# A change to a kernel

A Trainium2 kernel in raw Bass. Each change is traced through the code before it is run; then its result is given, and at the end why.

## The inputs

From the reference program:

~~~python
kernel_name = 'mk_flamingo_gated_d2_seqx_r8_b06e83'
~~~

The reference program's inputs, by name, type and shape:

~~~text
x: float32 [8, 256, 128]
ctx_1024: float32 [8, 512, 128]
g_xattn: float32 [2]
g_ffn: float32 [2]
L0_xattn_Wq: float32 [128, 128]
L0_xattn_bq: float32 [128]
L0_xattn_Wk: float32 [128, 128]
L0_xattn_bk: float32 [128]
L0_xattn_Wv: float32 [128, 128]
L0_xattn_bv: float32 [128]
L0_xattn_Wo: float32 [128, 128]
L0_xattn_bo: float32 [128]
L0_ffn_gate_w: float32 [8, 128]
L0_ffn_gate_b: float32 [8]
L0_ffn_w1: float32 [8, 512, 128]
L0_ffn_b1: float32 [8, 512]
L0_ffn_w2: float32 [8, 128, 512]
L0_ffn_b2: float32 [8, 128]
L1_xattn_sa_wq: float32 [128, 128]
L1_xattn_sa_bq: float32 [128]
L1_xattn_sa_wk: float32 [128, 128]
L1_xattn_sa_bk: float32 [128]
L1_xattn_sa_wv: float32 [128, 128]
L1_xattn_sa_bv: float32 [128]
L1_xattn_ln1_g: float32 [128]
L1_xattn_ln1_b: float32 [128]
L1_xattn_ca_wq: float32 [128, 128]
L1_xattn_ca_bq: float32 [128]
L1_xattn_ca_wk: float32 [128, 128]
L1_xattn_ca_bk: float32 [128]
L1_xattn_ca_wv: float32 [128, 128]
L1_xattn_ca_bv: float32 [128]
L1_xattn_ln2_g: float32 [128]
L1_xattn_ln2_b: float32 [128]
L1_xattn_fc1_w: float32 [128, 512]
L1_xattn_fc1_b: float32 [512]
L1_xattn_fc2_w: float32 [512, 128]
L1_xattn_fc2_b: float32 [128]
L1_xattn_ln3_g: float32 [128]
L1_xattn_ln3_b: float32 [128]
L1_ffn_g1: float32 [128]
L1_ffn_g2: float32 [128]
L1_ffn_wq: float32 [128, 128]
L1_ffn_wk: float32 [128, 32]
L1_ffn_wv: float32 [128, 32]
L1_ffn_wo: float32 [128, 128]
L1_ffn_gate: float32 [128, 4]
L1_ffn_w1: float32 [4, 128, 384]
L1_ffn_w2: float32 [4, 384, 128]
L1_ffn_w3: float32 [4, 128, 384]
~~~

## The kernel

This version passes the check below. Parts that the changes do not touch are left out, as marked.

~~~python
from contextlib import ExitStack
import numpy as np
import concourse.bass as bass
import concourse.mybir as mybir
from concourse.alu_op_type import AluOpType as ALU
F32 = mybir.dt.float32
BF16 = mybir.dt.bfloat16
ACT = mybir.ActivationFunctionType
AX = mybir.AxisListType
P = 128
D = 128
B = 8
SQ = 256
QT = SQ // P
SC = 512
# ... lines 16 to 22 left out
NG = HEADS // GH
VW = 32
SCALE = float(HD) ** -0.5
RING = 8
# ... lines 27 to 29 left out
HALF = B // 2
GT = HALF * QT
TILE = 256
NT = HALF * SQ // TILE + E0 - 1
WRING = 4
WCOLS = 2 * H0 + H0 // P + D
E1, H1 = 4, 384
T1 = H1 // P
HF = 512
BLK = 512
NBLK = B * SQ // BLK
BT = BLK // P
EPS = 1e-5
EPS_RMS = 1.1920928955078125e-07
class Att:
# ... lines 45 to 47 left out
        self.slots = HEADS * self.kt * SQ // 1024
# ... lines 49 to 51 left out
        self.avs = self.kt // 2
    def units(self, s):
        return 1 if self.rope and s % self.gs else 2
ATTS = [
    Att("att0", SC, False, False, True, "gate"),
# ... lines 57 to 59 left out
]
N = len(ATTS) * B
RUNS = [(0, N)]
def att(n):
    return ATTS[n // B]
# ... lines 65 to 71 stand in the diff
    if n < B and n % HALF == HALF - 1:
        return {4: [("ctx", n, 0)], 5: [("ctx", n, 1)], 6: [("aT", n, None)], 7: [("proj", n, None)],
                9: [("apply", n, None)], 10: [("nT", n, None)]}
    it = {6: [("ctx", n, 0)], 7: [("ctx", n, 1)], 15: [("nT", n, None)]}
    if a.wo:
        it[8] = [("aT", n, None)]
        it[11] = [("proj", n, None)]
        it[14] = [("apply", n, None)]
    else:
        it[8] = [("resid", n, None)]
        it[12] = [("apply", n, None)]
# ... lines 83 to 90 left out
def s_plan(lo, hi):
    plan = {(n, s): [] for n in range(lo, hi) for s in range(att(n).slots)}
    plan[None] = []
    for n in range(lo, hi):
        a = att(n)
        for t in range(a.slots):
            at = t - a.lead
# ... lines 98 to 101 left out
            else:
                p = att(n - 1)
                if p.slots < a.slots:
                    at = p.slots - p.lead + t * p.lead // a.lead
                elif p.slots > a.slots:
                    at = p.slots - 7 + t
                else:
                    at = p.slots + at
                plan[(n - 1, at)].append((n, t))
    return plan
def ffn_items():
    it = {}
    def put(n, p, *steps):
        it.setdefault((n, p), []).extend(steps)
    for i in range(NBLK):
# ... lines 117 to 126 left out
        put(n + 1, 2, ("f.gate", i, None))
        put(n + 1, 3, ("f.stat", i, 1))
        put(n + 1, 4, ("f.store", i, 0))
        put(n + 1, 5, ("f.again", i, None))
        put(n + 1, 6, ("f.stat", i, 2))
        put(n + 1, 7, ("f.store", i, 1))
        put(n + 1, 8, ("f.rms", i, None))
        put(n + 1, 10, ("f.gain1", i, None))
        put(n + 1, 11, ("f.nT", i, None))
# ... lines 136 to 142 stand in the diff
    return it
def tile_pace(g):
    per = 16 // att(HALF * g + HALF + TILES_AT // 16).slots
    return per, per
def moe0_items():
    it = {}
    def put(n, p, *steps):
        it.setdefault((n + p // 16, p % 16), []).extend(steps)
    for b in range(B):
        if b % HALF < HALF - 1:
            for p, kind in ((3, "m0.gate"), (6, "m0.choose"), (9, "m0.rank")):
                put(b + 2, p, (kind, b, None))
    for g in range(B // HALF):
        last = HALF * g + HALF - 1
        n = last + 1
        for p, kind in ((11, "m0.gate"), (12, "m0.choose"), (13, "m0.rank")):
# ... lines 159 to 165 left out
        per, rate = tile_pace(g)
# ... lines 167 to 185 left out
def tile_items():
    it = {}
    for g in range(B // HALF):
        per, rate = tile_pace(g)
        n = HALF * g + HALF
        for x in range((NT - 1) // rate + 3):
            steps = []
            for lag, kind in ((2, "m0.down"), (1, "m0.h"), (0, "m0.xT")):
                tiles = range(rate * (x - lag), rate * (x - lag) + rate)
                steps += [(kind, g, k) for k in tiles if 0 <= k < NT]
# ... lines 196 to 207 stand in the diff
WEIGHTS_AT = B + HALF - 1
def body(n, plan):
    a = att(n)
    lo, hi = run_of(n)
    items = {p: [] for p in range(16)}
    def put(p, *steps):
        items[p] += list(steps)
# ... lines 215 to 238 left out
        for p, st in post_items(n - 1).items():
# ... lines 240 to 251 left out
    for p in range(16):
        put(p, *MOE0_ITEMS.get((n, p), ()))
        put(p, *FFN_ITEMS.get((n, p), ()))
    out = []
    per = 16 // a.slots
    for s in range(a.slots):
        ahead = [(m, t, u) for m, t in plan[(n, s)] for u in range(att(m).units(t))]
        units = [s_units(*x) for x in ahead]
        if s >= a.gs:
            units += [[("AV", n, (s // a.gs - 1, x))] for x in range(a.avs) if (x + 1) * a.gs // a.avs - 1 == s % a.gs]
# ... lines 262 to 276 stand in the diff
    rest = chunks[1:]
    if not units:
        units = [[]]
    last, gaps = len(units) - 1, max(1, len(rest) - 1)
    out = list(chunks[0])
    for k, unit in enumerate(units):
        out += unit
        for i, chunk in enumerate(rest):
# ... lines 285 to 287 left out
def project(n):
    steps = [("q", n, None), ("qsplit", n, None), ("k", n, None), ("ksplit", n, 0)]
# ... lines 290 to 292 left out
def start_steps(plan):
    out = [("loadx", 0, None), ("loadin", 0, None), ("loadx", 1, None), ("loadin", 1, None)]
    out += [("xstat", 0, None), ("xapply", 0, None), ("xstat", 1, None), ("xT", 0, None)] + project(0)
    out += [("qstore", 0, None), ("kstore", 0, None)] + [("loadqk", 0, hf) for hf in range(QUARTERS)]
    out += [("xapply", 1, None), ("xT", 1, None), ("v", 0, None)] + project(1)
    out += [("loadx", 2, None)]
    for k, (n, s) in enumerate(plan[None]):
        for u in range(2):
            out += s_units(n, s, u)
        if k == att(0).gs:
# ... lines 303 to 346 stand in the diff
        plan = s_plan(lo, hi)
        out += start_steps(plan)
        for n in range(lo, hi):
            out += body(n, plan)
    return out + moe1_steps()
STEPS = all_steps()
def count(kinds, last=lambda st: True):
    at = {}
    for st in STEPS:
        if st[0] in kinds and last(st):
            at[st] = len(at)
    return at
# ... lines 359 to 366 stand in the diff
    return GROUP[("AV", n, (g, att(n).avs - 1))]
def heads_done(n, h):
    return slot(n, h // att(n).hps - 1) + 1
def ring_users():
    user = {}
    for st, c in RING_AT.items():
        if st[0] == "E":
            g = st[2] // att(st[1]).gs
            user[c] = ("av", group(st[1], g) + 1)
# ... lines 376 to 382 stand in the diff
IN_PER = {"att0": 16, "att1": 0, "att2": 32, "att3": 16}
OUT_PER = {"att0": 16, "att1": 32, "att2": 32, "att3": 32}
def in_count(n):
    return sum(IN_PER[att(m).name] for m in range(n % 2, n + 1, 2))
def out_count(n):
    return sum(OUT_PER[att(m).name] for m in range(n % 2, n + 1, 2))
def program(nc, dram, outs):
    es = ExitStack()
    with es:
        def sb(name, shape, dt=F32):
            return es.enter_context(nc.sbuf_tensor(name, shape, dt))
        def sem(name):
            return es.enter_context(nc.semaphore(name))
        def scratch(name, shape, dt=F32):
            return nc.dram_tensor(name, shape, dt, kind="Internal").ap()
        T = B * SQ
        feat = {n: scratch(f"feat_{n}", (P, T)) for n in ("att2", "ffn", "att3", "moe1")}
# ... lines 400 to 412 left out
        def block_rows(name, i):
            return rows[name][i * BLK:(i + 1) * BLK, :].rearrange("(t p) d -> p t d", p=P)
        e_ps = es.enter_context(nc.psum_tensor("e_ps", [P, 2, 1024], F32))
        s_ps = es.enter_context(nc.psum_tensor("s_ps", [P, 2, 512], F32))
        av_ps = es.enter_context(nc.psum_tensor("av_ps", [P, 512], F32))
        misc = es.enter_context(nc.psum_tensor("misc", [P, 512], F32))
        ident = sb("ident", [P, P])
# ... lines 420 to 443 left out
        w3_1 = wbig[:, E1 * H1:2 * E1 * H1].rearrange("p (e h) -> p e h", e=E1)
        w2_1 = wbig[:, 2 * E1 * H1:3 * E1 * H1].rearrange("p (e t d) -> p e t d", e=E1, t=H1 // P)
# ... lines 446 to 451 left out
        gw1 = sb("gw1", [P, E1])
# ... lines 453 to 458 left out
        prob = sb("prob", [P, RING, 1024])
        OT = sb("OT", [P, 2, NG, SQ])
# ... lines 461 to 464 left out
        qk = sb("qk", [P, 3 * SC])
# ... lines 466 to 475 left out
        att_o = sb("att_o", [P, QT, D])
        aT = sb("aT", [P, SQ])
        res = sb("res", [P, 2, QT, D])
        newres = sb("newres", [P, 2, QT, D])
        normed = sb("normed", [P, 2, QT, D])
        nT = sb("nT", [P, SQ])
        tmp = sb("tmp", [P, 512])
        mask_f = tmp[:, 0:2 * P].rearrange("p (a b) -> p a b", a=2)
        def norm_set(name, t):
            return {"stats": sb(f"{name}_stats", [P, t, 6]), "mv": sb(f"{name}_mv", [P, t, 2]),
# ... lines 486 to 492 stand in the diff
        xs_T = FB[:, 1, :].rearrange("p (a c) -> p a c", a=2)
        ys_out = FB[:, 3, :].rearrange("p (a t d) -> p a t d", a=2, t=QT)
# ... lines 495 to 506 stand in the diff
        lg4 = sb("lg4", [P, BT, E0])
        oh1 = sb("oh1", [P, BT, E0])
        comb = sb("comb", [P, NBLK, BT, E1])
        mx = sb("mx", [P, BT])
# ... lines 511 to 517 stand in the diff
        m0c = sb("m0c", [P, 1 + HALF + NT + E0 * E0 + P])
        pcol, steps_of, tile_no = m0c[:, 0:1], m0c[:, 1:1 + HALF], m0c[:, 1 + HALF:1 + HALF + NT]
        at = 1 + HALF + NT
        tri8 = m0c[:, at:at + E0 * E0].rearrange("p (f e) -> p f e", f=E0)
        below_f = m0c[:, at + E0 * E0:at + E0 * E0 + P]
# ... lines 523 to 548 left out
        out_stored = [sem("out_stored0"), sem("out_stored1")]
        s_filled = sem("s_filled")
        s_drained = sem("s_drained")
        e_filled = sem("e_filled")
        e_drained = sem("e_drained")
        av_filled = sem("av_filled")
        av_drained = sem("av_drained")
        misc_filled = sem("misc_filled")
        misc_drained = sem("misc_drained")
# ... lines 558 to 576 left out
        m0_xin = [sem("m0_xin0"), sem("m0_xin1")]
        m0_ystored = [sem("m0_ystored0"), sem("m0_ystored1")]
        y_back = [sem("y_back0"), sem("y_back1")]
        f_loaded = sem("f_loaded")
# ... lines 581 to 594 stand in the diff
        VECS = 16
        LATE = 16 * 8
        W1 = 16 * (2 + 3 * E1)
        Y_EVEN, Y_ODD = (NT + 1) // 2, NT // 2
        def wait_drained(eng, st):
            eng.wait_ge(misc_drained, MISC[st] + 1)
# ... lines 601 to 608 left out
        def _(sp):
            def first(dst, src):
# ... lines 611 to 613 left out
            def step(kind, n, arg):
                if kind in ("loadx", "loadin", "qstore", "kstore", "loadqk", "maxT", "loadres", "nT", "weights", "xstore"):
                    att_step(kind, n, arg)
                elif kind == "m0.xload":
                    if arg == 0:
                        sp.wait_ge(m0_sent, 16 * GT * (n + 1))
                    if m0_tile(n, arg):
                        prev = (n, arg - 2) if arg >= 2 else (n - 1, NT - 1 if (NT - 1) % 2 == arg else NT - 2)
                        sp.wait_ge(misc_filled, MISC[("m0.xT",) + prev] + 1)
# ... lines 623 to 628 left out
                elif kind == "f.load":
                    for m in (2 * B + 2 * n, 2 * B + 2 * n + 1):
                        sp.wait_ge(out_stored[m % 2], out_count(m))
                        sp.wait_ge(x_stored[m % 2], 16 * (B // 2))
                    if n:
                        sp.wait_ge(f_stored, 48 * n)
                    sp.dma_start(f_x, feat["ffn"][:, n * BLK:(n + 1) * BLK]).then_inc(f_loaded, 16)
                    sp.dma_start(f_res, block_rows("y2", n)).then_inc(f_loaded, 16)
                    sp.dma_start(f_res2, block_rows("x2", n)).then_inc(f_loaded, 16)
                elif kind == "f.store":
                    if arg == 0:
                        sp.wait_ge(f_stats, f_stat(n, 1))
                        sp.dma_start(block_rows("x3", n), f_res2).then_inc(f_stored, 16)
                    elif arg == 1:
                        sp.wait_ge(f_stats, f_stat(n, 2))
                        sp.dma_start(block_rows("z4", n), f_res).then_inc(f_stored, 16)
# ... lines 645 to 672 stand in the diff
                    if arg == 0:
                        sp.wait_ge(misc_filled, MISC[("m0.down", B // HALF - 1, NT - 1)] + 1)
                        sp.dma_start(fc1[:, :], dram["fc1"]).then_inc(w1_loaded, 16)
                    elif arg == 1:
                        sp.dma_start(fc2[:, :, :], dram["fc2"]).then_inc(w1_loaded, 16)
                    else:
                        k = arg - 2
                        dst, src = ((w1_1, "w1_1"), (w3_1, "w3_1"), (w2_1, "w2_1"))[k // E1]
                        sp.dma_start(dst[:, k % E1], dram[src][:, k % E1]).then_inc(w1_loaded, 16)
                elif kind == "loadx":
# ... lines 683 to 686 left out
                    if n >= B:
                        sp.wait_ge(out_stored[par], out_count(b))
# ... lines 689 to 693 left out
                elif kind == "loadin":
                    if n >= 2:
                        sp.wait_ge(misc_filled, MISC[("v", n - 2, None)] + 1)
                    if a.name == "att2":
                        sp.wait_ge(out_stored[par], out_count(n - B))
                    elif a.name == "att3":
                        sp.wait_ge(f_stored, 48 * (b // 2 + 1))
# ... lines 701 to 719 left out
                elif kind == "loadqk":
                    if n >= 2:
# ... lines 722 to 724 left out
                        sp.wait_ge(e_filled, done)
# ... lines 726 to 741 left out
                elif kind == "nT":
# ... lines 743 to 746 left out
                    sp.dma_start(batch_rows(RES[a.name][1], b), own[:, par, :, :]).then_inc(out_stored[par], 16)
                    if a.name in NEXT:
                        dst = feat[NEXT[a.name]].rearrange("p (b c) -> b p c", c=SQ)
                        sp.dma_start(dst[b], nT[:, :]).then_inc(out_stored[par], 16)
# ... lines 751 to 777 left out
            sp.wait_ge(m1_stored[0], 16 * NBLK // 2)
            sp.wait_ge(m1_stored[1], 16 * NBLK // 2)
        @block.gpsimd
        def _(po):
# ... lines 782 to 790 left out
            def split(src, parts, r, c0, c1, sem_in, need):
                po.wait_ge(sem_in, need)
# ... lines 793 to 809 left out
            def step(kind, n, arg):
# ... lines 811 to 820 left out
                elif kind == "maxsplit":
# ... lines 822 to 824 left out
                    po.wait_ge(s_drained, UNIT[("S", n, (last_slot, a.units(last_slot) - 1))] + 1)
# ... lines 826 to 841 left out
                elif kind in ("resid", "proj"):
                    po.wait_ge(rstd_ready, n)
                    po.wait_ge(stats_ready, n + 1)
                    rsqrt(LA, QT, att(n).tail == "rms").then_inc(rstd_ready, 1)
                elif kind == "f.stat":
                    po.wait_ge(f_rstd, f_stat(n, arg) - 1)
                    po.wait_ge(f_stats, f_stat(n, arg))
                    rsqrt(LF, BT, arg == 2).then_inc(f_rstd, 1)
                elif kind == "m0.wload":
                    po.wait_ge(m0_planned, 2 * n + 1)
                    if arg >= WRING:
                        wait_drained(po, ("m0.down", n, arg - WRING))
                    elif n:
                        wait_drained(po, ("m0.down", n - 1, NT - 1))
# ... lines 856 to 874 left out
                elif kind == "f.stat":
                    po.wait_ge(f_stats, f_stat(n, arg))
                    rsqrt(LF, BT, arg == 2).then_inc(f_rstd, 1)
# ... lines 878 to 880 left out
        def _(act):
            act.wait_ge(first_loaded, FIRST)
            act.activation(tg[:, :], gates[:, :], ACT.Tanh)
            act.activation(identb[:, :], ident[:, :], ACT.Copy)
            act.activation(qbias[:, :], cols[:, :], ACT.Copy, scale=SCALE)
            act.activation(maskb[:, :, :], mask_f, ACT.Copy).then_inc(consts_made, 1)
            act.wait_ge(consts_made, 1)
# ... lines 888 to 894 stand in the diff
                    a, c = att(n), SLOT[st]
                    act.wait_ge(e_filled, c + 1)
                    prob_free(st)
                    dst, src = prob[:, RING_AT[st] % RING, :], e_ps[:, c % 2, :]
# ... lines 899 to 901 left out
                    act.activation(dst, src, ACT.Exp).then_inc(e_drained, 1)
                elif kind == "AV" and st in GROUP:
                    act.wait_ge(av_filled, GROUP[st] + 1)
                    act.activation(OT[:, n % 2, arg[0], :], av_ps[:, 0:SQ], ACT.Copy).then_inc(av_drained, 1)
                elif kind == "xT":
                    act.wait_ge(misc_filled, MISC[st] + 1)
                    act.activation(inT[:, n % 2, :], misc[:, 0:SQ], ACT.Copy).then_inc(misc_drained, 1)
                elif kind == "q" and not att(n).rope:
                    act.wait_ge(misc_filled, MISC[st] + 1)
# ... lines 911 to 917 left out
                    act.sem_inc(misc_drained, 1)
                elif kind == "k" and not att(n).rope:
                    keys = att(n).keys
                    act.wait_ge(misc_filled, MISC[st] + 1)
# ... lines 922 to 928 left out
                    act.sem_inc(misc_drained, 1)
                elif kind == "maxT":
                    g = NG * n + arg
                    act.wait_ge(misc_filled, MISC[st] + 1)
                    if g >= 2:
                        act.wait_ge(rows_landed[arg % 2], 16 * (g // 2))
                    act.activation(mrow[:, arg % 2, :], misc[0:PARTS * GH, :].bitcast(BF16)[:, 0:SQ], ACT.Copy) \
                        .then_inc(misc_drained, 1)
                elif kind == "aT":
                    act.wait_ge(misc_filled, MISC[st] + 1)
                    act.activation(aT[:, :], misc[:, 0:SQ], ACT.Copy).then_inc(misc_drained, 1)
                elif kind == "nT":
                    act.wait_ge(misc_filled, MISC[st] + 1)
                    if 0 < n <= B:
                        act.wait_ge(misc_filled, MISC[("m0.gate", n - 1, None)] + 1)
                    elif n:
                        act.wait_ge(out_stored[1 - n % 2], out_count(n - 1))
                    act.activation(nT[:, :], misc[:, 0:SQ], ACT.Copy).then_inc(misc_drained, 1)
                elif kind == "m0.gate" and n == 0:
                    act.wait_ge(late_loaded, LATE)
                    act.activation(below[:, :], below_f, ACT.Copy).then_inc(below_made, 1)
                elif kind == "m0.xT":
                    act.wait_ge(misc_filled, MISC[st] + 1)
                    if arg >= 2:
                        act.wait_ge(e_filled, SLOT[("m0.h", n, arg - 2)] + 1)
                    act.activation(xs_T[:, arg % 2, :], misc[:, 0:TILE], ACT.Copy).then_inc(misc_drained, 1)
                elif kind == "m0.h":
                    c = SLOT[st]
                    act.wait_ge(e_filled, c + 1)
                    if arg >= 2:
                        act.wait_ge(misc_filled, MISC[("m0.down", n, arg - 2)] + 1)
# ... lines 960 to 963 left out
                    last.then_inc(e_drained, 1)
                elif kind == "f.h":
                    c = SLOT[st]
                    act.wait_ge(e_filled, c + 1)
# ... lines 968 to 972 left out
                    last.then_inc(e_drained, 1)
                elif kind == "f.down":
                    act.wait_ge(av_filled, GROUP[st] + 1)
                    act.activation(ysb, av_ps[:, :], ACT.Identity, bias=cols[:, CI["fc2_b"]:CI["fc2_b"] + 1]) \
                        .then_inc(av_drained, 1)
                elif kind == "f.nT":
                    act.wait_ge(misc_filled, MISC[st] + 1)
                    if n:
                        act.wait_ge(f_stored, 48 * n)
                    act.activation(fT, misc[:, :], ACT.Copy).then_inc(misc_drained, 1)
                elif kind == "m1.choose" and arg == 0:
                    act.wait_ge(exp_in, n + 1)
                    act.activation(lg3[:, :, 0:E1], lg2[:, :, 0:E1], ACT.Exp).then_inc(exp_out, 1)
                elif kind == "m1.h":
# ... lines 987 to 1000 stand in the diff
        def _(ve):
            ve.memset(Vx[:, :, :, :, :], 0.0)
            ve.drain()
            ve.memset(Vx[:, :, :, :, HD:HD + 1], 1.0)
# ... lines 1005 to 1024 left out
            def gate_of(name):
                return tg[:, GI[name]:GI[name] + 1]
# ... lines 1027 to 1049 left out
            def att_step(kind, n, arg):
# ... lines 1051 to 1078 left out
                elif kind == "xapply":
                    ve.drain()
                    ve.wait_ge(x_rstd, n + 1)
                    if n:
                        ve.wait_ge(misc_filled, MISC[("xT", n - 1, None)] + 1)
# ... lines 1084 to 1086 left out
                elif kind in ("q", "k") and a.rope:
                    first = 0 if kind == "q" else 2
# ... lines 1089 to 1091 left out
                    ve.wait_ge(misc_filled, MISC[st] + 1)
                    ve.wait_ge(stored[1 - par], 48 * ((n + 1) // 2))
                    ve.tensor_tensor(rt[:, 0, :], misc[:, 0:SQ], ropes[:, first, :], ALU.mult)
                    ve.tensor_tensor(rt[:, 1, :], misc[:, SQ:2 * SQ], ropes[:, first + 1, :], ALU.mult) \
                        .then_inc(misc_drained, 1)
# ... lines 1097 to 1100 left out
                elif kind == "v":
                    if n == 0:
                        ve.wait_ge(vecs_loaded, VECS)
                    ve.wait_ge(misc_filled, MISC[st] + 1)
                    if n >= 2:
                        ve.wait_ge(av_filled, group(n - 2, NG - 1) + 1)
                    dst = Vx[:, par, 0:a.kt, :, 0:HD]
                    src = misc[:, 0:a.kt * D].rearrange("p (t h d) -> p t h d", t=a.kt, h=HEADS)
                    for t in range(a.kt):
                        if a.rope:
                            last = ve.tensor_copy(dst[:, t], src[:, t])
                        else:
                            bv = vecs[:, VI[a.name + "_bv"], :].rearrange("p (h d) -> p h d", h=HEADS)
                            last = ve.tensor_tensor(dst[:, t], src[:, t], bv, ALU.add)
                    last.then_inc(misc_drained, 1)
# ... lines 1116 to 1164 left out
            def moe0_step(kind, n, arg):
# ... lines 1166 to 1178 left out
                elif kind == "m0.rank":
# ... lines 1180 to 1189 left out
                    else:
                        ve.tensor_copy(got, src)
                        ve.tensor_copy(cum[:, :], total).then_inc(misc_drained, 1)
# ... lines 1193 to 1196 left out
                elif kind == "m0.plan":
# ... lines 1198 to 1221 left out
                    else:
# ... lines 1223 to 1227 left out
                        ve.scalar_tensor_tensor(out=ypos[:, n, :], in0=yb[:, :], scalar=float(TILE), in1=rank[:, :],
                                                op0=ALU.mult, op1=ALU.add).then_inc(m0_planned, 1)
                elif kind == "m0.down":
                    ve.wait_ge(misc_filled, MISC[st] + 1)
# ... lines 1232 to 1235 left out
                    ve.tensor_tensor(ys_out[:, arg % 2, :, :], src, b2, ALU.add).then_inc(misc_drained, 1)
            def ffn_step(kind, n, arg):
                if kind == "f.back":
                    ve.wait_ge(misc_filled, MISC[(kind, n, None)] + 1)
                    ve.wait_ge(f_loaded, 48 * (n + 1))
                    ve.drain()
                    ve.tensor_tensor(f_res, as_rows(misc[:, :]), f_res, ALU.add).then_inc(misc_drained, 1)
                elif kind == "f.stat":
                    stats_of(LF, f_res2 if arg == 1 else f_res, BT).then_inc(f_stats, 1)
# ... lines 1245 to 1263 left out
                elif kind == "f.gain1":
                    ve.drain()
                    ve.tensor_tensor(f_out, f_out, over("g1", BT), ALU.mult).then_inc(f_normed, 1)
            def moe1_step(kind, n, arg):
                st, par = (kind, n, arg), n % 2
                if kind == "m1.gate":
                    ve.wait_ge(misc_filled, MISC[st] + 1)
                    ve.drain()
                    ve.tensor_copy(lg[:, :, 0:E1], misc[:, 0:BT * E1].rearrange("p (t e) -> p t e", e=E1)) \
                        .then_inc(misc_drained, 1)
                elif kind == "m1.choose":
                    bc = [P, BT, E1]
                    l, l2, l3 = lg[:, :, 0:E1], lg2[:, :, 0:E1], lg3[:, :, 0:E1]
                    def wide(v):
                        return v[:, :].unsqueeze(2).to_broadcast(bc)
                    ve.drain()
                    if arg == 0:
                        ve.tensor_reduce(mx[:, :], l, AX.X, ALU.max)
                        ve.drain()
                        ve.tensor_tensor(l2, l, wide(mx), ALU.subtract).then_inc(exp_in, 1)
# ... lines 1284 to 1292 left out
                    elif arg == 3:
                        ve.scalar_tensor_tensor(out=l2, in0=oh1[:, :, 0:E1], scalar=-2.0, in1=l, op0=ALU.mult,
                                                op1=ALU.add)
                        ve.drain()
                        one_hot(l3, l2, E1, BT)
                    else:
                        ve.tensor_tensor(l2, oh1[:, :, 0:E1], l3, ALU.add)
                        ve.drain()
                        ve.tensor_tensor(l3, l2, l, ALU.mult)
                        ve.drain()
                        ve.tensor_reduce(mx[:, :], l3, AX.X, ALU.add)
# ... lines 1304 to 1336 stand in the diff
        @block.tensor
        def _(pe):
            pe.wait_ge(consts_made, 1)
            def step(kind, n, arg):
                st = (kind, n, arg)
                if st in MISC and MISC[st]:
                    pe.wait_ge(misc_drained, MISC[st])
                if kind[0:3] == "m0.":
                    moe0_step(kind, n, arg)
                elif kind[0:2] == "f.":
                    ffn_step(kind, n, arg)
                elif kind[0:3] == "m1.":
# ... lines 1349 to 1354 stand in the diff
                return last
            def att_step(kind, n, arg):
                st, a, par = (kind, n, arg), att(n), n % 2
                Ks = k_heads(a.keys)
                if kind == "S":
                    s, u = arg
                    c = UNIT[st]
                    if u == 0 and s % (a.slots // QUARTERS) == 0:
                        pe.wait_ge(qk_loaded[par][s // (a.slots // QUARTERS)], 32 * (n // 2 + 1))
# ... lines 1364 to 1383 left out
                elif kind == "E":
                    c = SLOT[st]
                    if c == 0:
                        pe.wait_ge(operands_set, 16)
                    if arg % a.gs == 0:
# ... lines 1389 to 1395 stand in the diff
                            col = (hh * a.kt + t) * SQ
                            o = e_ps[:, c % 2, col:col + SQ]
                            if a.rope and t == 1:
                                o = e_ps[:, c % 2, col:col + P]
                                pe.matmul(o, Ks[0:KROWS, par, h, P:SQ], Qst[0:KROWS, par, h, P:SQ], start=True,
# ... lines 1401 to 1407 left out
                    last.then_inc(e_filled, 1)
                elif kind == "AV":
                    g, t0 = arg
                    if t0 == 0:
                        pe.wait_ge(e_drained, slot(n, (g + 1) * a.gs - 1) + 1)
                        if group(n, g):
                            pe.wait_ge(av_drained, group(n, g))
                    for t in range(t0 * a.kt // a.avs, (t0 + 1) * a.kt // a.avs):
                        for hh in range(GH):
                            h = GH * g + hh
                            place, off = RING_AT[("E", n, h // a.hps)] % RING, (h % a.hps) * a.kt + t
# ... lines 1419 to 1422 left out
                    if t0 == a.avs - 1:
                        last.then_inc(av_filled, 1)
                elif kind == "xT":
                    pe.wait_ge(x_normed, n + 1)
                    turn(misc, lambda t: xn[:, t, :], QT).then_inc(misc_filled, 1)
# ... lines 1428 to 1451 left out
                elif kind == "ctx":
                    if arg == 0:
                        pe.wait_ge(av_drained, group(n, NG - 1) + 1)
                    turn(misc, lambda g: OT[:, par, g, arg * P:arg * P + P], NG).then_inc(misc_filled, 1)
                elif kind == "aT":
                    turn(misc, lambda t: att_o[:, t, :], QT).then_inc(misc_filled, 1)
# ... lines 1458 to 1462 left out
                elif kind == "nT":
                    pe.wait_ge(norm_ready, n + 1)
                    src = zg[:, QT * (n % HALF):QT * (n % HALF) + QT, :] if a.tail == "gate" else normed[:, par, :, :]
                    turn(misc, lambda t: src[:, t, :], QT).then_inc(misc_filled, 1)
            def moe0_step(kind, n, arg):
# ... lines 1468 to 1485 left out
                elif kind == "m0.xT":
                    pe.wait_ge(m0_xin[arg % 2], 16 * (m0_tile(n, arg) + 1))
                    turn(misc, lambda t: xs_in[:, arg % 2, t, :], QT).then_inc(misc_filled, 1)
                elif kind == "m0.h":
# ... lines 1490 to 1496 stand in the diff
                    last.then_inc(e_filled, 1)
                elif kind == "m0.down":
                    pe.wait_ge(e_drained, SLOT[("m0.h", n, arg)] + 1)
                    for t in range(QT):
                        for x in range(H0 // P):
                            tokens = m0_hid[:, arg % 2, x * TILE + t * P:x * TILE + t * P + P]
                            last = pe.matmul(misc[:, t * D:t * D + D], tokens,
# ... lines 1504 to 1506 left out
            def ffn_step(kind, n, arg):
                st = (kind, n, arg)
                if kind == "f.h":
                    c = SLOT[st]
# ... lines 1511 to 1517 stand in the diff
                                         start=True, stop=True)
                    last.then_inc(e_filled, 1)
                elif kind == "f.down":
                    pe.wait_ge(av_drained, GROUP[st])
                    pe.wait_ge(e_drained, SLOT[("f.h", n, 1)] + 1)
                    for t in range(HF // P):
                        place = RING_AT[("f.h", n, t // 2)] % RING
                        last = pe.matmul(av_ps[:, :], fc2[:, t, :], prob[:, place, (t % 2) * BLK:(t % 2 + 1) * BLK],
                                         start=t == 0, stop=t == HF // P - 1)
                    last.then_inc(av_filled, 1)
                elif kind == "f.back":
                    pe.wait_ge(av_drained, GROUP[("f.down", n, None)] + 1)
                    turn(misc, lambda t: ysb[:, t * P:t * P + P], BT).then_inc(misc_filled, 1)
                elif kind == "f.nT":
                    pe.wait_ge(f_normed, n + 1)
                    turn(misc, lambda t: f_out[:, t, :], BT).then_inc(misc_filled, 1)
# ... lines 1534 to 1578 stand in the diff
    import concourse.bacc as bacc
    from concourse.bass_utils import run_bass_kernel_spmd
    a = {k: np.asarray(v) for k, v in inputs.items()}
    f32 = np.float32
# ... lines 1583 to 1639 left out
~~~

## The check

Each version is built for the chip and then run in the instruction-level simulator with its race detector on. The run must end, and the outputs must be finite and agree with the reference within bounds. A version can fail by a data race, a semaphore race, a deadlock, NaN or inf, wrong values, a read of memory that it has not written, or a refusal by the build. The simulator fills memory that was never written with NaN and refuses most reads of bytes that still belong to an earlier tile.

## Change 1, to the kernel above

~~~diff
--- before.py
+++ after.py
@@ -65,7 +65,7 @@
 def run_of(n):
     return next((lo, hi) for lo, hi in RUNS if lo <= n < hi)
 MISC_KINDS = ("xT", "q", "k", "v", "maxT", "ctx", "aT", "proj", "nT", "f.back", "f.nT", "m0.gate", "m0.rank",
-              "m0.xT", "m0.down", "m1.gate", "m1.spread", "m1.mask", "m1.back")
+              "m0.xT", "m0.down", "m1.gate", "m1.down")
 E_KINDS = ("E", "m0.h", "f.h", "m1.h")
 def post_items(n):
     a = att(n)
@@ -136,7 +136,7 @@
         put(n + 1, 12, ("f.store", i, 2))
     for i in range(NBLK - 1):
         n = 3 * B + 2 * i + 3
-        put(n, 3, ("m1.gload", i, None))
+        put(n, 3, ("m1.load", i, None))
         put(n, 8, ("m1.gate", i, None))
         for k in range(5):
             put(n, 9 + k, ("m1.choose", i, k))
@@ -196,12 +196,36 @@
             p = TILES_AT + x * per
             it[(n + p // 16, p % 16 // per)] = steps
     return it
+def expert_steps(i, k):
+    steps = []
+    if k:
+        steps.append(("m1.mul", i, ((k - 1) // T1, (k - 1) % T1)))
+    if k < E1 * T1:
+        steps.append(("m1.h", i, (k // T1, k % T1)))
+    return steps
+def expert_down(i, k):
+    return [("m1.down", i, k // T1 - 1)] if k and k % T1 == 0 else []
+def moe1_items():
+    it, left = {}, []
+    slots = att(N - 1).slots
+    for i in range(NBLK - 1):
+        for k in range(E1 * T1 + 1):
+            at = (2 * i + 3) * slots + 3 + k
+            steps = expert_steps(i, k)
+            if at < B * slots:
+                it[(3 * B + at // slots, at % slots)] = steps + expert_down(i, k)
+                if k == E1 * T1:
+                    it[(3 * B + at // slots, at % slots)].append(("m1.store", i, None))
+            else:
+                left.append((i, k))
+    return it, left
 def opens_half(n):
     return B <= n < 2 * B and n % HALF == 0
 FFN_ITEMS = ffn_items()
 TILES_AT = 24
 MOE0_ITEMS = moe0_items()
 TILE_ITEMS = tile_items()
+MOE1_ITEMS, MOE1_LEFT = moe1_items()
 QUARTERS = 4
 QH = HEADS // QUARTERS
 PARTS_AT = (0, 3, 7, 11)
@@ -262,15 +286,17 @@
         elif n > lo:
             p = att(n - 1)
             units += [[("AV", n - 1, (NG - 1, x))] for x in range(p.avs) if (x + 1) * a.gs // p.avs - 1 == s]
-        tiles = TILE_ITEMS.get((n, s), [])
-        units[1:1] = [[st] for st in tiles if st[0] == "m0.h"]
+        tiles = TILE_ITEMS.get((n, s), []) + MOE1_ITEMS.get((n, s), [])
+        units[1:1] = [[st] for st in tiles if st[0] in ("m0.h", "m1.h")]
         chunks = [[]]
         for p in range(per * s, per * s + per):
-            for st in items[p] + [st for st in tiles if st[0] != "m0.h" and p % per == per - 1]:
+            for st in items[p] + [st for st in tiles
+                                   if st[0] in ("m0.xT", "m0.down", "m1.down", "m1.store") and p % per == per - 1]:
                 if st[0] in MISC_KINDS:
                     chunks.append([])
                 chunks[-1].append(st)
         out.append(("E", n, s))
+        out += [st for st in tiles if st[0] == "m1.mul"]
         out += weave(units, chunks)
     return out
 def weave(units, chunks):
@@ -303,44 +329,21 @@
             out += [("maxT", 0, 0), ("qstore", 1, None), ("kstore", 1, None), ("loadin", 2, None)]
     return out + [("xstat", 2, None)]
 def moe1_steps():
-    n = N - 1
+    n, i = N - 1, NBLK - 1
     post = [st for p, sts in sorted(post_items(n).items()) for st in sts]
-    lag = 3
-    work = [(e, t) for e in range(E1) for t in range(T1)]
     out = [("loadres", n, None)] + [("AV", n, (NG - 1, p)) for p in range(att(n).avs)]
-    out += [("m1.load", 0, None), ("m1.spread", 0, None), ("m1.mask", 0, 0), ("m1.mask", 0, 1)]
-    for i in range(NBLK):
-        extra = {}
-        def put(k, *steps):
-            extra.setdefault(k, []).extend(steps)
-        if i == 0:
-            for k, st in zip((0, 1, 2, 5, 7, 8), post):
-                put(k, st)
-            put(4, ("m1.load", 1, None))
-        else:
-            put(1, ("m1.back", i - 1, None))
-            put(3, ("m1.store", i - 1, None))
-            if i + 1 < NBLK:
-                put(4, ("m1.load", i + 1, None))
-        if i == 1:
-            put(2, ("m1.gload", 3, None))
-            put(7, ("m1.gate", 3, None))
-            for k in range(5):
-                put(8 + k, ("m1.choose", 3, k))
-        for e in range(2, E1):
-            put(T1 * (e - 1), ("m1.mask", i, e))
-        if i + 1 < NBLK:
-            put(10, ("m1.spread", i + 1, None))
-            put(11, ("m1.mask", i + 1, 0))
-            put(12, ("m1.mask", i + 1, 1))
-        for k in range(len(work) + lag):
-            if k < len(work):
-                out.append(("m1.h", i, work[k]))
-            if k >= lag:
-                out.append(("m1.down", i, work[k - lag]))
-            out += extra.get(k, [])
-        out.append(("m1.y", i, None))
-    return out + [("m1.back", NBLK - 1, None), ("m1.store", NBLK - 1, None)]
+    extra = {k: [st] for k, st in zip((0, 1, 2, 4, 6, 7), post)}
+    extra[7].append(("m1.load", i, None))
+    work = MOE1_LEFT + [(i, k) for k in range(E1 * T1 + 1)]
+    first = len(MOE1_LEFT)
+    extra.setdefault(first, []).append(("m1.gate", i, None))
+    for k in range(5):
+        extra.setdefault(first + k, []).append(("m1.choose", i, k))
+    for x, (blk, k) in enumerate(work):
+        out += expert_steps(blk, k) + expert_down(blk, k) + extra.get(x, [])
+        if k == E1 * T1:
+            out.append(("m1.store", blk, None))
+    return out
 def all_steps():
     out = []
     for lo, hi in RUNS:
@@ -359,8 +362,9 @@
 MISC = count(MISC_KINDS)
 SLOT = count(E_KINDS)
 UNIT = count(("S",))
-GROUP = count(("AV", "f.down", "m1.y"), lambda st: st[0] != "AV" or st[2][1] == att(st[1]).avs - 1)
-M1H = count(("m1.h",))
+GROUP = count(("AV", "f.down"), lambda st: st[0] != "AV" or st[2][1] == att(st[1]).avs - 1)
+M1MUL = count(("m1.mul",))
+SLOT_STEP = {c: st for st, c in SLOT.items()}
 def slot(n, s):
     return SLOT[("E", n, s)]
 def group(n, g):
@@ -376,7 +380,7 @@
         elif st[0] == "f.h":
             user[c] = ("av", GROUP[("f.down", st[1], None)] + 1)
         else:
-            user[c] = ("m1", M1H[st] + 1)
+            user[c] = ("misc", MISC[("m1.down", st[1], st[2][0])] + 1)
     return user
 RING_AT = count(("E", "f.h", "m1.h"))
 USER = ring_users()
@@ -486,7 +490,6 @@
                     "rin": sb(f"{name}_rin", [P, t]), "rstd": sb(f"{name}_rstd", [P, t])}
         LX, LA, LF = norm_set("lx", QT), norm_set("la", QT), norm_set("lf", BT)
         FB = sb("FB", [P, 6, BLK])
-        OT4 = OT[:, :, :, :].rearrange("p a g c -> p (a g c)").rearrange("p (n c) -> p n c", n=4)
         def as_rows(buf):
             return buf.rearrange("p (t d) -> p t d", t=BT)
         xs_in = FB[:, 0, :].rearrange("p (a t d) -> p a t d", a=2, t=QT)
@@ -495,12 +498,9 @@
         yg = FB[:, 4, :].rearrange("p (a t d) -> p a t d", a=2, t=QT)
         ysb, fT = FB[:, 2, :], FB[:, 3, :]
         f_x, f_res, f_res2, f_out = FB[:, 0, :], as_rows(FB[:, 1, :]), as_rows(FB[:, 4, :]), as_rows(FB[:, 5, :])
-        m1_g = [FB[:, 5, :], FB[:, 3, :]]
-        m1_x = [FB[:, 0, :], OT4[:, 0, :]]
-        m1_res = [as_rows(FB[:, 1, :]), as_rows(OT4[:, 1, :])]
-        m1_res2 = [as_rows(FB[:, 4, :]), as_rows(OT4[:, 2, :])]
-        m1_out = [as_rows(FB[:, 5, :]), as_rows(OT4[:, 3, :])]
-        xe = [qk[:, 0:BLK], qk[:, BLK:2 * BLK]]
+        m1_x = [FB[:, 0, :], FB[:, 5, :]]
+        m1_res = [as_rows(FB[:, 1, :]), as_rows(FB[:, 3, :])]
+        m1_res2 = [as_rows(FB[:, 4, :]), as_rows(FB[:, 2, :])]
         lg = sb("lg", [P, BT, E0])
         lg2 = sb("lg2", [P, BT, E0])
         lg3 = sb("lg3", [P, BT, E0])
@@ -511,7 +511,6 @@
         mn = sb("mn", [P, BT])
         m0_hid = sb("m0_hid", [P, 2, H0 // P * TILE])
         ohb = sb("ohb", [P, QT, E0], BF16)
-        ohTf = sb("ohTf", [E1, BLK])
         ohs = sb("ohs", [P, GT, E0])
         rank = sb("rank", [P, GT])
         cum = sb("cum", [P, E0])
@@ -581,14 +580,10 @@
         f_normed = sem("f_normed")
         f_ydone = sem("f_ydone")
         f_stored = sem("f_stored")
-        m1_gin = [sem("m1_gin0"), sem("m1_gin1")]
         m1_loaded = [sem("m1_loaded0"), sem("m1_loaded1")]
         exp_in = sem("exp_in")
         exp_out = sem("exp_out")
-        m1_chosen = sem("m1_chosen")
         m1_gated = sem("m1_gated")
-        m1_used = sem("m1_used")
-        m1_ydone = sem("m1_ydone")
         m1_made = sem("m1_made")
         m1_stored = [sem("m1_stored0"), sem("m1_stored1")]
         FIRST = 16 * 6
@@ -645,28 +640,20 @@
                     else:
                         wait_drained(sp, ("f.nT", n, None))
                         sp.dma_start(feat["att3"][:, n * BLK:(n + 1) * BLK], fT).then_inc(f_stored, 16)
-                elif kind == "m1.gload":
-                    for m in (3 * B + 2 * n, 3 * B + 2 * n + 1):
-                        sp.wait_ge(out_stored[m % 2], out_count(m))
-                    if n < 2:
-                        sp.wait_ge(f_stored, 48 * NBLK)
-                    else:
-                        sp.wait_ge(misc_filled, MISC[("m1.gate", n - 2, None)] + 1)
-                    sp.dma_start(m1_g[n % 2], feat["moe1"][:, n * BLK:(n + 1) * BLK]).then_inc(m1_gin[n % 2], 16)
                 elif kind == "m1.load":
                     par = n % 2
                     for m in (3 * B + 2 * n, 3 * B + 2 * n + 1):
                         sp.wait_ge(out_stored[m % 2], out_count(m))
                     if n >= 2:
-                        sp.wait_ge(m1_made, n - 1)
-                    elif n == 1:
-                        sp.wait_ge(misc_filled, MISC[("ctx", N - 1, 1)] + 1)
+                        sp.wait_ge(m1_stored[par], 16 * (n // 2))
+                    else:
+                        sp.wait_ge(f_stored, 48 * NBLK)
                     sp.dma_start(m1_x[par], feat["moe1"][:, n * BLK:(n + 1) * BLK]).then_inc(m1_loaded[par], 16)
                     sp.dma_start(m1_res[par], block_rows("u", n)).then_inc(m1_loaded[par], 16)
                     sp.dma_start(m1_res2[par], block_rows("x3", n)).then_inc(m1_loaded[par], 16)
                 elif kind == "m1.store":
                     sp.wait_ge(m1_made, n + 1)
-                    sp.dma_start(block_rows("out", n), m1_out[n % 2]).then_inc(m1_stored[n % 2], 16)
+                    sp.dma_start(block_rows("out", n), m1_res2[n % 2]).then_inc(m1_stored[n % 2], 16)
             def att_step(kind, n, arg):
                 a, par, b = att(n), n % 2, n % B
                 if kind == "weights":
@@ -888,7 +875,7 @@
             def prob_free(st):
                 if RING_AT[st] >= RING:
                     which, need = USER[RING_AT[st] - RING]
-                    act.wait_ge(av_filled if which == "av" else m1_used, need)
+                    act.wait_ge(av_filled if which == "av" else misc_filled, need)
             def step(kind, n, arg):
                 st = (kind, n, arg)
                 if kind == "E":
@@ -987,14 +974,8 @@
                     c = SLOT[st]
                     act.wait_ge(e_filled, c + 1)
                     prob_free(st)
-                    act.activation(prob[:, RING_AT[st] % RING, 0:BLK], e_ps[:, c % 2, 0:BLK], ACT.Silu)
-                    act.activation(prob[:, RING_AT[st] % RING, BLK:2 * BLK], e_ps[:, c % 2, BLK:2 * BLK], ACT.Copy) \
+                    act.activation(prob[:, RING_AT[st] % RING, 0:BLK], e_ps[:, c % 2, 0:BLK], ACT.Tanh, scale=0.5) \
                         .then_inc(e_drained, 1)
-                elif kind == "m1.y":
-                    act.wait_ge(av_filled, GROUP[st] + 1)
-                    if n:
-                        act.wait_ge(misc_filled, MISC[("m1.back", n - 1, None)] + 1)
-                    act.activation(ysb, av_ps[:, :], ACT.Copy).then_inc(av_drained, 1)
             for st in STEPS:
                 step(*st)
         @block.vector
@@ -1304,33 +1285,30 @@
                         ve.drain()
                         ve.reciprocal(mn[:, :], mx[:, :])
                         ve.drain()
-                        ve.tensor_tensor(comb[:, n, :, :], l3, wide(mn), ALU.mult).then_inc(m1_chosen, 1)
-                elif kind == "m1.spread":
+                        ve.scalar_tensor_tensor(out=comb[:, n, :, :], in0=l3, scalar=0.5, in1=wide(mn), op0=ALU.mult,
+                                                op1=ALU.mult)
+                elif kind == "m1.mul":
+                    h = ("m1.h", n, arg)
+                    c = SLOT[h]
+                    hid = prob[:, RING_AT[h] % RING, 0:BLK]
+                    ve.wait_ge(e_drained, c + 1)
+                    ve.scalar_tensor_tensor(out=hid, in0=hid, scalar=1.0, in1=e_ps[:, c % 2, 0:BLK], op0=ALU.add,
+                                            op1=ALU.mult)
+                    ve.drain()
+                    ve.tensor_tensor(hid, e_ps[:, c % 2, BLK:2 * BLK], hid, ALU.mult).then_inc(m1_gated, 1)
+                elif kind == "m1.down":
+                    acc = m1_res[par]
                     ve.wait_ge(misc_filled, MISC[st] + 1)
-                    ve.tensor_copy(ohTf[0:E1, :], misc[0:E1, :]).then_inc(misc_drained, 1)
-                elif kind == "m1.mask":
-                    ve.wait_ge(misc_filled, MISC[st] + 1)
-                    ve.wait_ge(m1_loaded[par], 48 * (n // 2 + 1))
-                    k = n * E1 + arg - 2
-                    if k >= 0:
-                        ve.wait_ge(e_filled, SLOT[("m1.h", k // E1, (k % E1, T1 - 1))] + 1)
-                    ve.drain()
-                    ve.tensor_tensor(xe[arg % 2], m1_x[par], misc[:, :], ALU.mult).then_inc(misc_drained, 1)
-                elif kind == "m1.h":
-                    c = SLOT[st]
-                    ve.wait_ge(e_drained, c + 1)
-                    ve.drain()
-                    ve.tensor_tensor(prob[:, RING_AT[st] % RING, 0:BLK], prob[:, RING_AT[st] % RING, 0:BLK],
-                                     prob[:, RING_AT[st] % RING, BLK:2 * BLK], ALU.mult).then_inc(m1_gated, 1)
-                elif kind == "m1.back":
-                    ve.wait_ge(misc_filled, MISC[st] + 1)
-                    if n >= 2:
-                        ve.wait_ge(m1_stored[par], 16 * (n // 2))
-                    ve.drain()
-                    ve.tensor_tensor(m1_res[par], as_rows(misc[:, :]), m1_res[par], ALU.add).then_inc(misc_drained, 1)
-                    ve.drain()
-                    ve.scalar_tensor_tensor(out=m1_out[par], in0=m1_res[par], scalar=gate_of("moe1"), in1=m1_res2[par],
-                                            op0=ALU.mult, op1=ALU.add).then_inc(m1_made, 1)
+                    ve.drain()
+                    for t in range(BT):
+                        last = ve.scalar_tensor_tensor(out=acc[:, t, :], in0=misc[:, t * D:t * D + D],
+                                                       scalar=comb[:, n, t, arg:arg + 1], in1=acc[:, t, :], op0=ALU.mult,
+                                                       op1=ALU.add)
+                    last.then_inc(misc_drained, 1)
+                    if arg == E1 - 1:
+                        ve.drain()
+                        ve.scalar_tensor_tensor(out=m1_res2[par], in0=acc, scalar=gate_of("moe1"), in1=m1_res2[par],
+                                                op0=ALU.mult, op1=ALU.add).then_inc(m1_made, 1)
             ve.wait_ge(consts_made, 1)
             for st in STEPS:
                 step(*st)
@@ -1349,6 +1327,11 @@
                     moe1_step(kind, n, arg)
                 else:
                     att_step(kind, n, arg)
+            def slot_free(c):
+                pe.wait_ge(e_drained, c - 1)
+                kind, n, arg = SLOT_STEP[c - 2]
+                if kind == "m1.h":
+                    pe.wait_ge(m1_gated, M1MUL[("m1.mul", n, arg)] + 1)
             def turn(dst, src, tiles):
                 for t in range(tiles):
                     last = pe.transpose(dst[:, t * P:t * P + P], src(t), ident[:, :])
@@ -1389,7 +1372,7 @@
                         g = arg // a.gs
                         pe.wait_ge(rows_landed[g % 2], 16 * ((NG * n + g) // 2 + 1))
                     if c >= 2:
-                        pe.wait_ge(e_drained, c - 1)
+                        slot_free(c)
                     for hh in range(a.hps):
                         h = arg * a.hps + hh
                         for t in range(a.kt):
@@ -1490,7 +1473,7 @@
                     c = SLOT[st]
                     pe.wait_ge(m0_win[arg % WRING], 16 * (w_uses(n, arg) + 1))
                     wait_drained(pe, ("m0.xT", n, arg))
-                    pe.wait_ge(e_drained, c - 1)
+                    slot_free(c)
                     for t in range(H0 // P):
                         last = pe.matmul(e_ps[:, c % 2, t * TILE:(t + 1) * TILE], w_0[:, arg % WRING, t * P:t * P + P],
                                          xs_T[:, arg % 2, :], start=True, stop=True)
@@ -1511,7 +1494,7 @@
                     if n == 0:
                         pe.wait_ge(w1_loaded, W1)
                     pe.wait_ge(f_loaded, 48 * (n + 1))
-                    pe.wait_ge(e_drained, c - 1)
+                    slot_free(c)
                     for u in range(2):
                         t = 2 * arg + u
                         last = pe.matmul(e_ps[:, c % 2, u * BLK:(u + 1) * BLK], fc1[:, t * P:t * P + P], f_x,
@@ -1534,45 +1517,27 @@
             def moe1_step(kind, n, arg):
                 st, par = (kind, n, arg), n % 2
                 if kind == "m1.gate":
-                    pe.wait_ge(m1_gin[par], 16 * (n // 2 + 1))
+                    pe.wait_ge(m1_loaded[par], 48 * (n // 2 + 1))
                     for t in range(BT):
-                        last = pe.matmul(misc[:, t * E1:t * E1 + E1], m1_g[par][:, t * P:t * P + P], gw1[:, :],
+                        last = pe.matmul(misc[:, t * E1:t * E1 + E1], m1_x[par][:, t * P:t * P + P], gw1[:, :],
                                          start=True, stop=True)
                     last.then_inc(misc_filled, 1)
-                elif kind == "m1.spread":
-                    pe.wait_ge(m1_chosen, n + 1)
-                    for t in range(BT):
-                        last = pe.transpose(misc[0:E1, t * P:t * P + P], comb[:, n, t, :], ident[:, :])
-                    last.then_inc(misc_filled, 1)
-                elif kind == "m1.mask":
-                    sel = ident[0:E1, arg:arg + 1].to_broadcast([E1, P])
-                    pe.matmul(misc[:, :], sel, ohTf[0:E1, :], start=True, stop=True).then_inc(misc_filled, 1)
                 elif kind == "m1.h":
                     c, (e, t) = SLOT[st], arg
                     if e == 0 and t == 0:
                         pe.wait_ge(m1_loaded[par], 48 * (n // 2 + 1))
-                    if t == 0:
-                        wait_drained(pe, ("m1.mask", n, e))
-                    pe.wait_ge(e_drained, c - 1)
+                    slot_free(c)
                     pe.matmul(e_ps[:, c % 2, 0:BLK], w1_1[:, e, t * P:t * P + P], m1_x[par], start=True, stop=True)
-                    pe.matmul(e_ps[:, c % 2, BLK:2 * BLK], w3_1[:, e, t * P:t * P + P], xe[e % 2], start=True,
+                    pe.matmul(e_ps[:, c % 2, BLK:2 * BLK], w3_1[:, e, t * P:t * P + P], m1_x[par], start=True,
                               stop=True).then_inc(e_filled, 1)
                 elif kind == "m1.down":
-                    e, t = arg
-                    k = M1H[("m1.h", n, arg)]
-                    if k % (E1 * T1) == 0:
-                        pe.wait_ge(av_drained, GROUP[("m1.y", n, None)])
-                    pe.wait_ge(m1_gated, k + 1)
-                    end = e == E1 - 1 and t == T1 - 1
-                    place = RING_AT[("m1.h", n, arg)] % RING
-                    pe.matmul(av_ps[:, :], w2_1[:, e, t, :], prob[:, place, 0:BLK], start=e == 0 and t == 0, stop=end) \
-                        .then_inc(m1_used, 1)
-                    if end:
-                        pe.wait_ge(m1_used, k + 1)
-                        pe.sem_inc(av_filled, 1)
-                elif kind == "m1.back":
-                    pe.wait_ge(av_drained, GROUP[("m1.y", n, None)] + 1)
-                    turn(misc, lambda t: ysb[:, t * P:t * P + P], BT).then_inc(misc_filled, 1)
+                    pe.wait_ge(m1_gated, M1MUL[("m1.mul", n, (arg, T1 - 1))] + 1)
+                    for x in range(BT):
+                        for t in range(T1):
+                            tokens = prob[:, RING_AT[("m1.h", n, (arg, t))] % RING, x * P:x * P + P]
+                            last = pe.matmul(misc[:, x * D:x * D + D], tokens, w2_1[:, arg, t, :], start=t == 0,
+                                             stop=t == T1 - 1)
+                    last.then_inc(misc_filled, 1)
             for st in STEPS:
                 step(*st)
 def kernel(**inputs):
~~~

### Trace

1. The diff in order.
- `MISC_KINDS`: drops `f`-independent `m1.spread`, `m1.mask`, `m1.back`; keeps `m1.gate` and now counts `m1.down` as a single step per expert.
- `ffn_items`: `m1.gload` becomes `m1.load` at position 3.
- New `expert_steps`, `expert_down`, `moe1_items`, giving `MOE1_ITEMS` and `MOE1_LEFT`.
- `body`: `m1.h` joins the units, `m1.mul` follows E, `m1.down`/`m1.store` join the chunks.
- `moe1_steps`: rewritten tail for the last block.
- `GROUP`, `M1MUL`, `SLOT_STEP`, `USER`: counters.
- Buffers: `m1_x`, `m1_res`, `m1_res2` on FB planes; `OT4`, `xe`, `ohTf` gone.
- Semaphores: `m1_gin`, `m1_chosen`, `m1_used`, `m1_ydone` gone.
- SP: load waits and the store's source. ACT: tanh only. VectorE: `m1.mul`, accumulating `m1.down`. PE: `slot_free`, new `m1.h`, `m1.down`, gate from `m1_x`.

2. Sizes. The old `OT4` split `2 * NG * 256` columns into four planes used as 512 wide, so NG is 4. T1 = 3 and E1 = 4, so each block has k = 0..12. The slot count of att3 stands on a left-out line; with 8 slots, block 0 covers at = 27..39, block 1 covers 43..55, and block 2 covers 59..71, of which k = 5..12 go to `left`.

3. FB planes. Does a load overwrite planes the FFN still uses? Blocks 0 and 1 both execute `sp.wait_ge(f_stored, 48 * NBLK)`. The last of those stores waits for `f.nT` to drain and reads fT, so earlier reads of `f_x`, `ysb` and `f_out` lie behind it. Block 2 waits `m1_stored[0]` ≥ 16 and block 3 waits `m1_stored[1]` ≥ 16, the counts of stores 0 and 1. Store 0 waits `m1_made` 1, set after the last accumulation. Closed.

4. e_ps halves. VectorE now reads `e_ps[:, c % 2, ...]` after ACT has drained it. Could PE overwrite it? `slot_free(c)` waits `e_drained` ≥ c-1 and, if slot c-2 is an `m1.h`, `m1_gated` ≥ its M1MUL + 1. In a body slot the order is E = c, `m1.mul` of the previous h, h = c+1, then E = c+2, h = c+3. Slot c+3 waits for the multiply of c+1, which VectorE reaches before PE's own step needs it. In the tail the order is mul(k-1), h(k), so after the tail's first h each h reuses the half of the h two before it, whose mul is already earlier in the list. Each half is two banks, so the other half's writer is in other banks. Closed.

5. `m1.mul` operands. The first instruction takes `hid` from SBUF and one PSUM input; the second takes one PSUM input and `hid`. The Trainium skill's PSUM page allows one tensor input from PSUM. A `ve.drain()` separates them. Arithmetic: (tanh(a/2)+1)·a·b is twice silu(a)·b, and comb now carries 0.5. Closed.

6. Ring. Ring entries alternate E and h in the body, so an entry returns after four slots. h(e,0) at slot s is consumed by `m1.down` at slot s+3; the reuse at s+4 waits `misc_filled` ≥ `MISC[("m1.down", ...)] + 1`. In the tail eight h's pass before reuse, more than three. Closed.

7. misc. `m1.down` writes misc only after the generic `pe.wait_ge(misc_drained, MISC[st])`. Its four column ranges each finish their start/stop group before the next starts, so a later start clearing bits does not lose an open sum. It needs `m1_gated` for (arg, T1-1), and later multiplies increment in order. Closed.

8. comb in the body. Who writes `comb[:, n]` before `m1.down` multiplies by `comb[:, n, t, arg:arg + 1]`? Only `m1.choose` with arg 4, in the printed lines. With per = 2, choose 4 for block 0 is at position 9+4 = 13, slot 6. `m1.down` of expert 0 is k = 3, slot 3+3 = 6, emitted at p % 2 == 1, which is p = 13. The list is `items[p] + [st for st in tiles ...]`, so choose 4 precedes down; the VectorE queue runs them in that order, with `ve.drain()` in between. Blocks 1 and 2 have the same offsets: block 2's k = 3 is at 62, position slot 6 of n = 31. It closes, with no slack.

9. comb in the tail. `work = MOE1_LEFT + [(i, k) ...]`, `first = len(MOE1_LEFT)`, here 8. `extra[first]` gets `m1.gate` then choose 0; `extra.setdefault(first + k, ...)` puts choose 1 at 9, choose 2 at 10, choose 3 at 11, choose 4 at 12. The loop is `out += expert_steps(blk, k) + expert_down(blk, k) + extra.get(x, [])`. At x = 8 the work is (3, 0): h(0,0), then gate, choose 0. At x = 9: mul, h, choose 1. At x = 10: mul, h, choose 2. At x = 11 the work is (3, 3): mul(0,2), h(1,0), then `expert_down(3, 3)` = `("m1.down", 3, 0)`, then choose 3. At x = 12: mul, h, then choose 4.

10. Does a wait move that read past the write? VectorE runs STEPS in order, and `m1.down` is step x = 11 on that same engine, ahead of choose 4. It waits `misc_filled`, which PE raises after `m1_gated`; nothing in it needs choose 4, so it proceeds without a hang. The result does not depend on the value of `first`: down is at first+3, choose 4 at first+4.

11. What does the read find? `comb` is `[P, NBLK, BT, E1]` and index 3 is written only by choose 4 of block 3 in the printed code; the old list had `m1.gate` 3 in block 1 and its choose steps long before use. No wait on a semaphore is involved, since `m1_chosen` was removed along with the steps that waited on it. The bytes are never written at that time, so they hold NaN. The product `misc * NaN + acc` makes every row of `m1_res[1]` NaN. Experts 1 to 3 come after x = 12 and add finite terms to NaN. The final instruction puts NaN in `m1_res2[1]`, and store 3 sends it to `out`.

12. Remaining places. The tail's `extra[7]` needs six post steps, as the old zip also had six positions; the deciding att3 flags are on left-out lines. `m1.load` 3 follows `nT` of N-1 in the same list, so its `out_stored` count is reachable before gate at x = 8.

13. Weighing. The early read of `comb[:, 3]` happens on every schedule, since it is program order on one engine. No race needs to occur, and nothing hangs. Raw SBUF that was never written carries NaN, so the forecast is NaN arising in block 3's first accumulation; being named as an unwritten read is the nearer alternative.

Verdict before the run: it produces NaN or inf (chance of passing: 4 in 100).

### Result

The version read memory that it had not written, or went out of bounds.

~~~text
RuntimeError: Attempt to read data for sbuf tensor comb (id: 68) accessed memory that's uninitialized
~~~

## Trying a fix

Steps 9 to 11 found this: the message's uninitialized `comb` is index 3, read by `("m1.down", 3, 0)` at `first + 3` before choose 4 at `first + 4`. All five choose steps must stand by `first + 2`; packing them leaves the gate behind its load.

~~~diff
--- before.py
+++ after.py
@@ -339,5 +339,5 @@
     extra.setdefault(first, []).append(("m1.gate", i, None))
     for k in range(5):
-        extra.setdefault(first + k, []).append(("m1.choose", i, k))
+        extra.setdefault(first + k // 2, []).append(("m1.choose", i, k))
     for x, (blk, k) in enumerate(work):
         out += expert_steps(blk, k) + expert_down(blk, k) + extra.get(x, [])
~~~

Choose 0 and 1 now stand at `first`, 2 and 3 at `first + 1`, and 4 at `first + 2`, one entry before the first down of block 3. Their order is kept, and each printed branch begins behind `ve.drain()`. Choose 1 likely waits for the exponential, which ACT reaches without a later step, so no cycle appears. The remaining risk is a second fault in the last block or in numeric results that the aborted run never reached. Chance of passing: 88 in 100.

The patched version passed the check.

The patched version passed the check; it was not run on a chip. The patch cures the fault by order alone and gives up only the spread of the choose steps. Packing just choose 3 and 4 into `first + 2` would also do, by the printed order. The message names only `comb`; index 3 follows from the printed order. The forecast guessed at choose 1's wait, on left-out lines.

## Why change 1 failed

The stated check decides: a version can fail by a read of memory that it has not written, and the message shows this read of `comb` refused. VectorE runs STEPS in list order, so the writer has to stand ahead of the reader in that list. On a chip the multiply would take stale bytes as routing weights, by the code's order: harm, not run. The earlier kernel queued `("m1.choose", 3, k)` in block 1, and its `m1.spread` waited on `m1_chosen`.

The trace in hindsight. Steps 9 to 11 reached the real cause. The forecast outcome was nevertheless not the reported one, since step 13 chose NaN. False words: step 13, "the forecast is NaN arising in block 3's first accumulation", and step 11, "The product `misc * NaN + acc` makes every row of `m1_res[1]` NaN": the simulator refused the read, so no product was formed. For the same reason step 11's "Experts 1 to 3 come after x = 12 and add finite terms to NaN" and "The final instruction puts NaN in `m1_res2[1]`, and store 3 sends it to `out`" are false of this run: it stopped before any of these. Step 13 did name the unwritten read as the nearer alternative.

Step 2's 8 slots and step 12's six post steps rested on left-out lines. The run got far enough to read `comb`, so building the step list did not fail. The patched version's pass supports the closures in steps 3 to 8, in the simulator only.

To carry over. When a change turns a table read into a step on the same in-order engine and removes the semaphore that guarded it, list the emission index of the last writer and of the first reader for the tail block as well as for the blocks woven into the body.
